# A change to a kernel

A Trainium2 kernel in raw Bass. Each change is traced through the code before it is run; then its result is given, and at the end why.

## The inputs

From the reference program:

~~~python
kernel_name = 'mk_audio_tower_d1_tok_aud1d512_r4_f5ffe8'
~~~

The reference program's inputs, by name, type and shape:

~~~text
x: float32 [64, 4000]
L0_attn_W_in: float32 [644, 128]
L0_attn_conv_w: float32 [384, 1, 4]
L0_attn_conv_b: float32 [384]
L0_attn_dt_bias: float32 [4]
L0_attn_A_log: float32 [4]
L0_attn_D: float32 [4]
L0_attn_norm_w: float32 [256]
L0_attn_W_out: float32 [128, 256]
L0_ffn_gate_w: float32 [128, 16]
L0_ffn_w1: float32 [16, 128, 512]
L0_ffn_b1: float32 [16, 512]
L0_ffn_w2: float32 [16, 512, 128]
L0_ffn_b2: float32 [16, 128]
L0_ffn_sw1: float32 [128, 512]
L0_ffn_sb1: float32 [512]
L0_ffn_sw2: float32 [512, 128]
L0_ffn_sb2: float32 [128]
~~~

## The kernel

This version passes the check below. Parts that the changes do not touch are left out, as marked.

~~~python
from contextlib import ExitStack
import numpy as np
import concourse.bass as bass
from concourse import mybir
F32 = mybir.dt.float32
F16 = mybir.dt.float16
BF16 = mybir.dt.bfloat16
I32 = mybir.dt.int32
U32 = mybir.dt.uint32
ALU = mybir.AluOpType
ACT = mybir.ActivationFunctionType
AX = mybir.AxisListType
B, S = 64, 33
HOP = 128
NBLK = S + 1
TOK = 3 * S
T = -(-B // 3)
PAIRS = T // 2
BANKS = -(-T // 4)
PAIR = 2 * TOK
NTOK = B * S
D, DIN, NST, NH, HD = 128, 256, 64, 4, 64
E, HID, HC = 16, 512, 4
CAP = NTOK // E
EPS = 1e-5
MAIN = 128
LEFT = CAP - MAIN
NL = E * LEFT
SLOTB = 16
SLOTA = -(-CAP // SLOTB)
ROW = D + E
GROUPS = 3
BIG = 4096.0
VALUE0 = T * TOK // 2
XCUT = ((0, 2), (2, 6), (6, 12), (12, 17), (17, 22))
AHEAD = 12
# ... lines 37 to 41 left out
DIGITS = 15
ABOVE = -280.5
ENOUGH = 8 * ABOVE + CAP - 0.5
WORK = 7500
QUARTER = E // 4
SEGC = 15
SEGS = -(-T * NH // SEGC)
def program(nc, a):
    ctx = ExitStack()
    with ctx:
        def sb(name, shape, dt=F32):
            return ctx.enter_context(nc.sbuf_tensor(name, shape, dt))
        def sem(name):
            return ctx.enter_context(nc.semaphore(name))
# ... lines 56 to 61 left out
        norm_w, conv_w, conv_b, d_col = cols[:, 0:2], cols[:, 2:14], cols[:, 14:17], cols[:, 17:19]
        rows = sb("rows", [TOK, 8])
        dt_bias, a_log = rows[:, 0:NH], rows[:, NH:2 * NH]
        tri = sb("tri", [TOK, TOK])
        seg = sb("seg", [TOK, TOK + S])
        later, upto = seg[:, 0:TOK], seg[:, TOK:TOK + S]
        ident = sb("ident", [128, 128])
        ones = sb("ones", [128, TOK])
        gate_w = sb("gate_w", [128, E])
        sw1 = sb("sw1", [128, HID])
        sw2 = sb("sw2", [128, HC, D])
        sb2 = sb("sb2", [TOK, D])
        biases = sb("biases", [128, HC + E * HC + E])
        sb1, b1, b2 = biases[:, 0:HC], biases[:, HC:HC + E * HC], biases[:, HC + E * HC:]
        w1 = sb("w1", [128, E, HID])
        w2 = sb("w2", [128, E, HC * D])
        consts = sb("consts", [128, 256 + 4 * (DIGITS + 1) + 5 * (DIGITS + 1) + 16 + T + QUARTER + NL + E + 4 + SLOTB + MAIN])
        at = 0
        def const(n):
            nonlocal at
            at += n
            return consts[:, at - n:at]
        same_e = const(128)
        below = const(128)
        digits = const(4 * (DIGITS + 1))
        digit_i = const(5 * (DIGITS + 1)).bitcast(I32).rearrange("p (m k) -> p m k", k=5)
        iota16 = const(16)
        value = const(T)
        diag = const(QUARTER)
        earlier = const(NL)
        own_e = const(E)
        valid = const(1)
        invalid = const(1)
        dummy = const(1)
        last_a = const(1)
        slide = const(SLOTB + MAIN)
        h = sb("h", [TOK, T, D])
        u = sb("u", [TOK, T, D])
        uT = sb("uT", [128, T * TOK])
        o = sb("o", [TOK, T, D + 1])
        table = sb("table", [TOK, T, ROW])
        stats = sb("stats", [TOK, T, 6])
        small = sb("small", [TOK, 8, T])
        nmean, rstd, s_sum, s_dif, s_sq, s_var, shift = (small[:, n, :] for n in range(7))
        zero = sb("zero", [128, D])
        half_neg = sb("half_neg", [TOK, T])
        share = sb("share", [128, 1])
        eps2 = sb("eps2", [TOK, 2])
        dtw = sb("dtw", [TOK, 6, T * NH])
        dt_x, dt_abs, dt_exp, dt_log, dt, decay = (dtw[:, n, :] for n in range(6))
        rms = sb("rms", [TOK, 2, T])
        exp_a = sb("exp_a", [TOK, NH])
        work = sb("work", [128, WORK])
        used = [0]
        def carve(p, *shape):
            n = int(np.prod(shape))
            used[0] += n
            assert used[0] <= WORK
            ap = work[0:p, used[0] - n:used[0]]
            names = "abcd"[:len(shape)]
            if len(shape) == 1:
                return ap
            return ap.rearrange(f"p ({' '.join(names)}) -> p {' '.join(names)}", **dict(zip(names[1:], shape[1:])))
        taps3 = carve(128, 3, PAIR)
        tap1 = carve(128, 3, PAIR)
        conv = carve(128, 3, PAIR)
        xs2 = carve(128, 2, 2, PAIR)
        bs = carve(NST, 2, PAIR)
        cs = carve(NST, 2, PAIR)
        zs = carve(128, 2, PAIR)
        xrow = carve(TOK, 2, DIN)
        g_tri = carve(TOK, 2, TOK)
        gm = carve(TOK, 2, NH, TOK)
        skip = carve(128, 2, 128)
        yg = carve(128, 2, 2, PAIR)
        ysq2 = carve(128, 2, PAIR)
        ysq = carve(128, PAIR)
        ysq_last = carve(128, 2, PAIR)
        samples = xT[:, :, :].rearrange("p k n -> p (k n)")
        decays = samples[0:TOK, 0:T * NH * S].rearrange("p (t n) -> p t n", n=S)
        spread = table[:, :, :].rearrange("p t c -> p (t c)")[:, 0:T * NH * S].rearrange("p (t n) -> p t n", n=S)
        used[0] = 0
        got = carve(128, E + 2, ROW)
        ys = carve(128, 4, D)
        yl = carve(NL, 2, D)
        hid = carve(128, 2, HC, PAIR)
        stage = carve(TOK, 2, 2, D)
        xe = xT[:, 0, 0:E * CAP].rearrange("p (e c) -> p e c", e=E)
        ye = uT[:, 0:E * CAP].rearrange("p (e c) -> p e c", e=E)
        mx = sb("mx", [TOK, T])
        den = sb("den", [TOK, T])
        rden = sb("rden", [TOK, T])
        ex = sb("ex", [TOK, T, E])
        prob = sb("prob", [TOK, 8 * GROUPS, E])
        pse = sb("pse", [128, GROUPS, TOK])
        hits = xT[:, 1, 0:2 * GROUPS * TOK].bitcast(F16)[:, 0:3 * GROUPS * TOK]\
            .rearrange("p (k g n) -> p k g n", k=3, g=GROUPS)
        cnt = sb("cnt", [128, 3], F16)
        met = sb("met", [128, 3])
        cand = sb("cand", [128, 5], I32)
        settled = sb("settled", [128, 5], I32)
        digit = sb("digit", [128, 1])
        digit_bits = sb("digit_bits", [128, 1], I32)
        same16 = sb("same16", [128, 128], F16)
        m6 = sb("m6", [128, 2, GROUPS, TOK])
        ge = sb("ge", [128, GROUPS, TOK])
        even = ge[:, :, :].bitcast(I32)
        signs = hits[:, 2, :, :]
        rank = sb("rank", [128, 2, GROUPS, TOK])
        tot = sb("tot", [128, 6])
        pre = sb("pre", [128, 6])
        off = sb("off", [128, 6])
        pos = sb("pos", [128, GROUPS, TOK])
        pos_i = sb("pos_i", [TOK, E, T], I32)
        pa_i = sb("pa_i", [TOK, E, T], I32)
        pb_i = sb("pb_i", [TOK, E, T], I32)
        pa_h = sb("pa_h", [TOK, E, T], F16)
        pb_h = sb("pb_h", [TOK, E, T], F16)
        iota_t = sb("iota_t", [TOK, SLOTB, T], F16)
        value16 = sb("value16", [TOK, T], F16)
        slide16 = sb("slide16", [128, SLOTB + MAIN], F16)
        sel16 = sb("sel16", [128, NL], F16)
        hotV = o[:, :, :].rearrange("p t c -> p (t c)")[:, 0:T * E * SLOTA // 2].bitcast(F16)\
            .rearrange("p (e n t) -> p e n t", e=E, n=SLOTA)
        hotA = xT[0:TOK, 1, 0:T * E * SLOTA // 2].bitcast(F16).rearrange("p (e n t) -> p e n t", e=E, n=SLOTA)
        hotB = u[:, :, :].rearrange("p t c -> p (t c)").bitcast(F16).rearrange("p (e n t) -> p e n t", e=E, n=SLOTB)
        dg = sb("dg", [QUARTER * SLOTA, 4, QUARTER, SLOTB], F16)
        dgl = sb("dgl", [QUARTER * SLOTA, NL], F16)
        idx = sb("idx", [128, E], U32)
        idx_l = sb("idx_l", [NL, 2], U32)
        idx_lf = sb("idx_lf", [NL, 1])
        idx_rowf = sb("idx_rowf", [NL, NL])
        eqm = sb("eqm", [NL, NL])
        eqe = sb("eqe", [NL, NL])
        dup = sb("dup", [NL, 4])
        idx_s = sb("idx_s", [NL, 1], U32)
        sc_l = sb("sc_l", [NL, E + 1])
        yel = sb("yel", [128, NL])
        ps = ctx.enter_context(nc.psum_tensor("ps", [128, 8, 512], F32))
        psf = ps[:, :, :].rearrange("p b n -> p (b n)")
        x_ld = {c: sem(f"x_ld{c}") for c, _ in XCUT}
        ld = {n: sem("ld_" + n) for n in (
            "wtok", "w_in", "cols", "rows", "tri", "seg", "ident", "w_out", "gate", "sw1", "sw2",
            "sb2", "biases", "w1", "w2", "consts")}
        h_mm, h_sb, st_a = sem("h_mm"), sem("h_sb"), sem("st_a")
        var_ok, pow_ok, u_ok, uT_mm, uT_sb = sem("var_ok"), sem("pow_ok"), sem("u_ok"), sem("uT_mm"), sem("uT_sb")
        dt_mm, dtx_ok, log_ok, dec_ok, spread_ok, seg_mm, seg_ok, lm_ok = (sem(n) for n in (
            "dt_mm", "dtx_ok", "log_ok", "dec_ok", "spread_ok", "seg_mm", "seg_ok", "lm_ok"))
        v_step, a_step, p_step = sem("v_step"), sem("a_step"), sem("p_step")
        ua_ok, u2a_ok, u2p_ok, shift_ok, mean_ok = (sem(n) for n in ("ua_ok", "u2a_ok", "u2p_ok", "shift_ok", "mean_ok"))
        prep_v, prep_p, exp_a_ok = sem("prep_v"), sem("prep_p"), sem("exp_a_ok")
        x_mm, bc_mm, z_mm, y_mm, xtr_mm, g_mm, o_mm = (sem(n) for n in (
            "x_mm", "bc_mm", "z_mm", "y_mm", "xtr_mm", "g_mm", "o_mm"))
        taps, gtri_ok, sq_ok, xrow_ok, o_sb = (sem(n) for n in (
            "taps", "gtri_ok", "sq_ok", "xrow_ok", "o_sb"))
        bc_ok, yg_ok, xs_ok, zs_ok, gm_ok, ysq_ok = (sem(n) for n in (
            "bc_ok", "yg_ok", "xs_ok", "zs_ok", "gm_ok", "ysq_ok"))
        conv_ok, tap1_zero, ysq_last_ok = sem("conv_ok"), sem("tap1_zero"), sem("ysq_last_ok")
        tap_v, tap0_ok, ms_ok, rms_ok = (sem(n) for n in ("tap_v", "tap0_ok", "ms_ok", "rms_ok"))
        h2_ok, st2_ok, u2_ok, u2T_mm, u2T_sb, hb_ok = (sem(n) for n in (
            "h2_ok", "st2_ok", "u2_ok", "u2T_mm", "u2T_sb", "hb_ok"))
        lg_mm, sm_v, sm_a, prob_ok, pT_mm, pT_sb, tab_st = (sem(n) for n in (
            "lg_mm", "sm_v", "sm_a", "prob_ok", "pT_mm", "pT_sb", "tab_st"))
        cmp_ok, sign_ok, even_ok, cnt_mm, srch_v, l1_mm, hid_ok, l2_mm, stg_ok = (sem(n) for n in (
            "cmp_ok", "sign_ok", "even_ok", "cnt_mm", "srch_v", "l1_mm", "hid_ok", "l2_mm", "stg_ok"))
        out_st = [sem("out_st0"), sem("out_st1")]
        tot_ok, off_mm, pos_ok, posT_mm, hot_ok, lst_mm = (sem(n) for n in (
            "tot_ok", "off_mm", "pos_ok", "posT_mm", "hot_ok", "lst_mm"))
        zero_ok, odd_st = sem("zero_ok"), sem("odd_st")
        added, joined = [sem("added0"), sem("added1")], sem("joined")
        hot_a = sem("hot_a")
        dg_ok, idx_mm, idx_ok, dgl_ok = sem("dg_ok"), sem("idx_mm"), sem("idx_ok"), sem("dgl_ok")
        left_idx_ok = sem("left_idx_ok")
        got_ld = [sem(f"got_ld{n}") for n in range(E + 2)]
        xe_mm, xe_sb, e1_mm, e1_ok, e2_mm, ye_ok, yt_mm, ys_ok = (sem(n) for n in (
            "xe_mm", "xe_sb", "e1_mm", "e1_ok", "e2_mm", "ye_ok", "yt_mm", "ys_ok"))
        yel_ok, left_ok, left_mm, dup_ok = sem("yel_ok"), sem("left_ok"), sem("left_mm"), sem("dup_ok")
        table_dram = nc.dram_tensor("table_dram", (T * TOK, ROW), F32).ap()
        out = a["out"]
        odd_dram = nc.dram_tensor("odd_dram", (NTOK, D), F32).ap()
        block = ctx.enter_context(nc.Block())
        def tile_of(ap, t, n=1):
            return ap[:, bass.ds(t * TOK, n * TOK)]
        def by_seq(ap):
            return ap.rearrange("p (s k) -> p s k", k=S)
        def pair(i):
            return not isinstance(i, int) or 0 <= i < PAIRS
        def steady(eng, block_):
            with eng.Fori(0, (PAIRS - 4) // 2) as r:
                for q in range(2):
                    block_(2 * r + (3 + q), (3 + q) % 2)
            for i in range(3 + 2 * ((PAIRS - 4) // 2), PAIRS + 2):
                block_(i, i % 2)
        def seg_part(c):
            return slice(c * SEGC, min((c + 1) * SEGC, T * NH))
        def seg_bank(c):
            return ps[0:TOK, (4, 7, 5)[c % 3], 0:S * (min((c + 1) * SEGC, T * NH) - c * SEGC)]
        def first_pair(i):
            return isinstance(i, int) and i == 0
        def last(i):
            return isinstance(i, int) and i == PAIRS - 1
        def ps_h(t, n=1):
            return psf[0:TOK, bass.ds(t * 128, n * 128)]
        XA, XB, BC = ps[:, 0, 0:PAIR], ps[:, 0, PAIR:2 * PAIR], ps[:, 1, 0:PAIR]
        Z = ps[:, 2, 0:2 * PAIR]
        G = ps[0:TOK, 3, 0:2 * TOK].rearrange("p (j k) -> p j k", j=2)
        Y = ps[:, 4:6, 0:PAIR]
        XR = ps[0:TOK, 6, :].rearrange("p (j c) -> p j c", j=2)
        O, O_last = (ps[0:TOK, b, 0:2 * (D + 1)].rearrange("p (j c) -> p j c", j=2) for b in (7, 5))
        @block.sync
        def _(sp):
            for dst, name, key in (
                    (wtok[:, :], "wtok", "wtok"), *((xT[:, :, c * TOK:n * TOK], c, n) for c, n in XCUT), (w_in[:, :], "w_in", "w_in"),
                    (ident[:, :], "ident", "ident"), (rows[:, :], "rows", "rows"), (tri[:, :], "tri", "tri"),
                    (seg[:, :], "seg", "seg"), (cols[:, :], "cols", "cols"),
                    (w_out_raw[:, :, :], "w_out", "w_out"), (gate_w[:, :], "gate_w", "gate"),
                    (consts[:, :], "consts", "consts"), (sw1[:, :], "sw1", "sw1"), (sw2[:, :, :], "sw2", "sw2"),
                    (sb2[:, :], "sb2", "sb2"), (biases[:, :], "biases", "biases"),
                    (w1[:, :, :], "w1", "w1"), (w2[:, :, :], "w2", "w2")):
                if isinstance(name, int):
                    sp.dma_start(dst, a["xT"][:, :, name * TOK:key * TOK]).then_inc(x_ld[name], 16)
                    continue
                sp.dma_start(dst, a[name]).then_inc(ld[key], 16)
            sp.wait_ge(zero_ok, 1)
            sp.dma_start(odd_dram.rearrange("(p r) c -> p r c", r=B // 2),
                         zero[0:NTOK // (B // 2), :].unsqueeze(1).broadcast_to([NTOK // (B // 2), B // 2, D])).then_inc(odd_st, 16)
            sp.wait_ge(prob_ok, 2)
            sp.dma_start(table_dram.rearrange("(t p) c -> p t c", p=TOK), table[:, :, :]).then_inc(tab_st, 16)
            with sp.Fori(0, PAIRS // 2) as i:
                for q in range(2):
                    sp.wait_ge(stg_ok, 2 * i + q + 1)
                    sp.dma_start(out[bass.ds((2 * i + q) * PAIR, PAIR), :].rearrange("(j p) c -> p j c", p=TOK),
                                 stage[:, q, :, :]).then_inc(out_st[q], 16)
            sp.wait_ge(stg_ok, PAIRS)
            sp.dma_start(out[(PAIRS - 1) * PAIR:NTOK - S, :], stage[:, 0, 0, :]).then_inc(out_st[0], 16)
            sp.dma_start(out[NTOK - S:NTOK, :], stage[0:S, 0, 1, :]).then_inc(out_st[0], 16)
        @block.tensor
        def _(pe):
            def project(p):
                if pair(p) and pair(p - 1):
                    pe.wait_ge(taps, 3 * p)
                if pair(p):
                    pe.matmul(BC, w_in[:, 512:640], tile_of(uT, 2 * p, 2), start=True, stop=True).then_inc(bc_mm, 1)
                    for dst, c in ((XA, 256), (XB, 384)):
                        mm = pe.matmul(dst, w_in[:, c:c + 128], tile_of(uT, 2 * p, 2), start=True, stop=True)
                    mm.then_inc(x_mm, 1)
            def block_mm(i, q):
                if pair(i):
                    if pair(i - 1):
                        pe.wait_ge(gtri_ok, i)
                    pe.wait_ge(bc_ok, i + 1)
                    for j in range(2):
                        mm = pe.matmul(G[:, j, :], bs[:, q, j * TOK:(j + 1) * TOK], cs[:, q, j * TOK:(j + 1) * TOK],
                                       start=True, stop=True)
                    mm.then_inc(g_mm, 1)
                project(i + 2)
                if pair(i):
                    pe.wait_ge(xs_ok, i + 1)
                    for j in range(2):
                        for c in range(2):
                            mm = pe.transpose(XR[:, j, c * 128:(c + 1) * 128], xs2[:, q, c, j * TOK:(j + 1) * TOK],
                                              ident[:, :])
                    mm.then_inc(xtr_mm, 1)
                    if pair(i - 1):
                        pe.wait_ge(zs_ok, i)
                    for c in range(2):
                        mm = pe.matmul(Z[:, c * PAIR:(c + 1) * PAIR], w_in[:, c * 128:(c + 1) * 128],
                                       tile_of(uT, 2 * i, 2), start=True, stop=True)
                    mm.then_inc(z_mm, 1)
                if pair(i):
                    if pair(i - 1):
                        pe.wait_ge(yg_ok, i)
                    else:
                        pe.wait_ge(seg_ok, SEGS)
                    for c in range(2):
                        pe.matmul(Y[:, c, :], skip[:, c, :], xs2[:, q, c, :], start=True, stop=False)
                if pair(i - 2):
                    pe.wait_ge(yg_ok, i - 1)
                    if last(i - 2):
                        pe.wait_ge(ysq_last_ok, 1)
                    else:
                        pe.wait_ge(ysq_ok, i - 1)
                    if pair(i - 3) and not last(i - 2):
                        pe.wait_ge(o_sb, i - 2)
                    o_ps = O_last if last(i - 2) else O
                    for j in range(2):
                        for c in range(2):
                            pe.matmul(o_ps[:, j, 0:D], yg[:, q, c, j * TOK:(j + 1) * TOK], w_out[:, c, :],
                                      start=(c == 0), stop=(c == 1))
                        if last(i - 2):
                            for c in range(2):
                                mm = pe.matmul(o_ps[:, j, D:D + 1], ysq_last[:, c, j * TOK:(j + 1) * TOK], share[:, :],
                                               start=(c == 0), stop=(c == 1))
                        else:
                            mm = pe.matmul(o_ps[:, j, D:D + 1], ysq[:, j * TOK:(j + 1) * TOK], share[:, :],
                                           start=True, stop=True)
                    mm.then_inc(o_mm, 1)
                if pair(i):
                    pe.wait_ge(gm_ok, i + 1)
                    pe.wait_ge(xrow_ok, i + 1)
                    for j in range(2):
                        for hh in range(NH):
                            mm = pe.matmul(Y[64 * (hh % 2):64 * (hh % 2) + 64, hh // 2, j * TOK:(j + 1) * TOK],
                                           xrow[:, j, hh * HD:(hh + 1) * HD], gm[:, j, hh, :], start=False, stop=(j == 1))
                    mm.then_inc(y_mm, 1)
            pe.wait_ge(ld["wtok"], 16)
            for t in range(T):
                if t in x_ld:
                    pe.wait_ge(x_ld[t], 16)
                for half in range(2):
                    mm = pe.matmul(ps_h(t), xT[:, half, t * TOK:(t + 1) * TOK], wtok[:, half * D:(half + 1) * D],
                                   start=(half == 0), stop=(half == 1))
                mm.then_inc(h_mm, 1)
            pe.wait_ge(ld["ident"], 16)
            def turn_tiles(t0, t1):
                for t in range(t0, t1):
                    pe.wait_ge(ua_ok if t % 2 else u_ok, t // 2 + 1)
                    pe.transpose(psf[:, t * 128:t * 128 + TOK], u[:, t, 0:D], ident[0:TOK, 0:TOK]).then_inc(uT_mm, 1)
            for k, (t0, t1) in enumerate(NORM1):
                pe.wait_ge(h_sb, -(-t1 // 4))
                turn_tiles(t0, t1)
                if k == 0:
                    pe.wait_ge(ld["w_in"], 16)
                    pe.wait_ge(uT_sb, 2)
                    project(0)
                for t in range(t0, t1):
                    pe.wait_ge(uT_sb, t // 4 + 1)
                    mm = pe.matmul(ps[0:TOK, 6, t * NH:(t + 1) * NH], tile_of(uT, t), w_in[:, 640:644],
                                   start=True, stop=True)
            mm.then_inc(dt_mm, 1)
            project(1)
            pe.wait_ge(dtx_ok, 1)
            pe.wait_ge(ld["seg"], 16)
            for c in range(SEGS):
                pe.wait_ge(spread_ok, c + 1)
                if c >= 3:
                    pe.wait_ge(seg_ok, c - 2)
                pe.matmul(seg_bank(c), later, spread[:, seg_part(c), :].rearrange("p t n -> p (t n)"),
                          start=True, stop=True).then_inc(seg_mm, 1)
            pe.wait_ge(prep_v, 1)
            for i in range(3):
                block_mm(i, i % 2)
            steady(pe, block_mm)
            def l1(p):
                for c in range(HC):
                    mm = pe.matmul(ps[:, 2 * (p % 2) + c // 2, (c % 2) * PAIR:(c % 2 + 1) * PAIR],
                                   sw1[:, c * 128:(c + 1) * 128], tile_of(uT, 2 * p, 2), start=True, stop=True)
                mm.then_inc(l1_mm, 1)
            def l2(p):
                pe.wait_ge(hid_ok, p + 1)
                if p >= 2:
                    pe.wait_ge(stg_ok, p - 1)
                for j in range(2):
                    for c in range(HC):
                        mm = pe.matmul(ps[0:TOK, 4 + p % 2, j * D:(j + 1) * D], hid[:, p % 2, c, j * TOK:(j + 1) * TOK],
                                       sw2[:, c, :], start=(c == 0), stop=(c == HC - 1))
                mm.then_inc(l2_mm, 1)
            pe.wait_ge(ld["gate"], 16)
            pe.wait_ge(zs_ok, PAIRS)
            pe.wait_ge(yg_ok, PAIRS)
            pe.wait_ge(ld["sw1"], 16)
            def turn2(t0, t1):
                for t in range(t0, t1):
                    if t in N2_V:
                        pe.wait_ge(u2_ok, N2_V.index(t) + 1)
                    elif t in N2_A:
                        pe.wait_ge(u2a_ok, N2_A.index(t) + 1)
                    else:
                        pe.wait_ge(u2p_ok, N2_P.index(t) + 1)
                    if t == 20:
                        pe.wait_ge(o_sb, PAIRS)
                    pe.transpose(psf[:, t * 128:t * 128 + TOK], table[:, t, 0:D], ident[0:TOK, 0:TOK]).then_inc(u2T_mm, 1)
            def logits(t0, t1):
                for t in range(t0, t1):
                    pe.wait_ge(u2T_sb, t // 4 + 1)
                    mm = pe.matmul(ps[0:TOK, 6, t * E:(t + 1) * E], tile_of(uT, t), gate_w[:, :], start=True, stop=True)
                return mm
            turn2(0, 8)
            logits(0, 4)
            turn2(8, 12)
            pe.wait_ge(u2T_sb, 2)
            l1(0)
            logits(4, 8)
            turn2(12, 16)
            logits(8, 16)
            turn2(16, T)
            logits(16, T).then_inc(lg_mm, 1)
            pe.wait_ge(prob_ok, 1)
            for g in range(GROUPS):
                mm = pe.transpose(ps[:, 7, g * TOK:(g + 1) * TOK],
                                  prob[:, 8 * g:8 * g + 8, :].rearrange("p t e -> p (t e)"), ident[0:TOK, 0:TOK])
            mm.then_inc(pT_mm, 1)
            l1(1)
            pe.wait_ge(ld["sw2"], 16)
            pe.wait_ge(prep_p, 9)
            pe.wait_ge(pT_sb, 1)
            for m in range(DIGITS):
                pe.wait_ge(cmp_ok, m + 1)
                pe.wait_ge(sign_ok, m + 1)
                pe.matmul(ps[:, 7, 0:3], same16[:, :], cnt[:, :], start=True, stop=True).then_inc(cnt_mm, 1)
                if m % 2:
                    l1(m // 2 + 2)
                else:
                    l2(m // 2)
            l1(9)
            pe.wait_ge(tot_ok, 1)
            pe.matmul(ps[:, 7, 0:6], same_e, pre[:, :], start=True, stop=False)
            pe.matmul(ps[:, 7, 0:6], below, tot[:, :], start=False, stop=True).then_inc(off_mm, 1)
# ... lines 470 to 476 left out
            def lists(k, t0, t1):
                es = slice(QUARTER * k, QUARTER * (k + 1))
                for t in range(t0, t1):
                    mm = pe.matmul(ps[0:QUARTER * SLOTA, 6 + k % 2, 0:QUARTER * SLOTB],
                                   hotV[:, es, :, t].rearrange("p e n -> p (e n)"),
                                   hotB[:, es, :, t].rearrange("p e n -> p (e n)"), start=(t == 0), stop=(t == T - 1))
                return mm
            def index_column(k):
                pe.wait_ge(dg_ok, k + 1)
                if k == 2:
                    pe.wait_ge(idx_ok, 1)
                if k == 3:
                    pe.wait_ge(left_idx_ok, 1)
                for b in range(SLOTB):
                    mm = pe.matmul(ps[:, 2 + k % 2, 0:QUARTER], slide16[0:QUARTER * SLOTA, SLOTB - b:SLOTB - b + MAIN],
                                   dg[:, k, :, b], start=(b == 0), stop=(b == SLOTB - 1))
                mm.then_inc(idx_mm, 1)
            def left_column(n):
                pe.wait_ge(dgl_ok, n)
                if n > 1:
                    pe.wait_ge(idx_ok, 3)
                rows_ = dgl[:, 0:n * NL // 2]
                mm = pe.matmul(ps[0:n * NL // 2, 4 - n, 16:17], rows_, sel16[0:QUARTER * SLOTA, 0:1], start=True, stop=True)
                if n > 1:
                    mm = pe.matmul(ps[0:NL, 4 - n, 32:32 + NL], sel16[0:QUARTER * SLOTA, :], rows_, start=True, stop=True)
                mm.then_inc(idx_mm, 1)
# ... lines 503 to 518 left out
            def first_left(n):
                pe.wait_ge(got_ld[E + n], 16)
                item = n * (E // 2 + 1)
                if n:
                    pe.wait_ge(xe_sb, item - 1)
                m = NL // 2 * (n + 1)
                pe.transpose(ps[:, 7 - item % 2, 0:m], got[0:m, E + n, 0:D], ident[0:m, 0:m]).then_inc(xe_mm, 1)
            def first(e):
                item = e + 1 + e // (E // 2)
                pe.wait_ge(got_ld[e], 16)
                if item >= 2:
                    pe.wait_ge(xe_sb, item - 1)
                pe.transpose(ps[:, 7 - item % 2, 128:256], got[:, e, 0:D], ident[:, :]).then_inc(xe_mm, 1)
            def layer1(e):
                pe.wait_ge(xe_sb, e + 2 + e // (E // 2))
                if e >= 2:
                    pe.wait_ge(e1_ok, e - 1)
                elif e:
                    pe.wait_ge(dup_ok, 1)
                b = 2 * (e % 2)
                for c in range(HC):
                    mm = pe.matmul(ps[:, b + c // 2, (c % 2) * CAP:(c % 2 + 1) * CAP], w1[:, e, c * 128:(c + 1) * 128],
                                   xe[:, e, :], start=True, stop=True)
                mm.then_inc(e1_mm, 1)
            def layer2(e):
                pe.wait_ge(e1_ok, e + 1)
                if e >= 2:
                    pe.wait_ge(ys_ok, e - 1)
                for c in range(HC):
                    mm = pe.matmul(ps[:, 4 + e % 2, 0:CAP], w2[:, e, c * D:(c + 1) * D], hid[:, e % 2, c, 0:CAP],
                                   start=(c == 0), stop=(c == HC - 1))
                mm.then_inc(e2_mm, 1)
            def turn(e):
                pe.wait_ge(ye_ok, e + 1)
                if e >= 2:
                    pe.wait_ge(ys_ok, e - 1)
                pe.transpose(ps[:, 4 + e % 2, 256:384], ye[:, e, 0:MAIN], ident[:, :]).then_inc(yt_mm, 1)
# ... lines 556 to 575 left out
        def _(act):
            def last_taps(p):
                if pair(p):
                    for mm_, cc in ((bc_mm, (2,)), (x_mm, (0, 1))):
                        act.wait_ge(mm_, p + 1)
                        if pair(p - 1):
                            act.wait_ge(conv_ok, 2 * p - (cc == (2,)))
                        for c in cc:
                            raw = (XA, XB, BC)[c]
# ... lines 585 to 589 left out
            def swish_bc(p, q):
                if pair(p):
                    act.wait_ge(conv_ok, 2 * p + 1)
                    if pair(p - 2):
                        act.wait_ge(g_mm, p - 1)
                    act.activation(bs[:, q, :], conv[0:NST, 2, :], ACT.Silu)
                    act.activation(cs[:, q, :], conv[NST:2 * NST, 2, :], ACT.Silu).then_inc(bc_ok, 1)
            def swish_x(p, q):
                if pair(p):
                    act.wait_ge(conv_ok, 2 * p + 2)
                    if pair(p - 2):
                        act.wait_ge(y_mm, p - 1)
                    act.activation(xs2[:, q, :, :], conv[:, 0:2, :], ACT.Silu).then_inc(xs_ok, 1)
            def block_act(i, q, part=None):
                swish_bc(i + 1, 1 - q)
                last_taps(i + 2)
                if pair(i):
                    act.wait_ge(xtr_mm, i + 1)
                    if pair(i - 1):
                        act.wait_ge(y_mm, i)
                    act.activation(xrow[:, :, :], XR, ACT.Copy).then_inc(xrow_ok, 1)
                swish_x(i + 1, 1 - q)
                if pair(i):
                    act.wait_ge(z_mm, i + 1)
                    if pair(i - 1):
                        act.wait_ge(yg_ok, i)
                    act.activation(zs[:, :, :].rearrange("p c n -> p (c n)"), Z, ACT.Silu).then_inc(zs_ok, 1)
                if pair(i - 1) and not last(i - 1):
                    act.wait_ge(yg_ok, i)
                    if pair(i - 2):
                        act.wait_ge(ysq_ok, i - 1)
                    act.activation(ysq2[:, :, :], yg[:, 1 - q, :, :], ACT.Square).then_inc(sq_ok, 1)
                if part is not None:
                    part()
                if pair(i - 2):
                    act.wait_ge(o_mm, i - 1)
                    act.activation(o[:, bass.ds(2 * (i - 2), 2), :], O_last if last(i - 2) else O, ACT.Copy)\
                       .then_inc(o_sb, 1)
            act.wait_ge(p_step, 1)
            act.activation(zs[0:TOK, 0, 0:T], half_neg[:, :], ACT.Silu).then_inc(a_step, 1)
            def keep_h(g):
                n = min(4, T - 4 * g)
                act.wait_ge(h_mm, 4 * g + n)
                act.activation(h[:, 4 * g:4 * g + n, :].rearrange("p t c -> p (t c)"), ps_h(4 * g, n), ACT.Copy)\
                   .then_inc(h_sb, 1)
            def normalise(t0, t1, src, dst, ok):
                for t in range(t0 + 1, t1, 2):
                    act.activation(dst[:, t, 0:D], src[:, t, :], ACT.Identity, scale=rstd[:, t:t + 1],
                                   bias=shift[:, t:t + 1]).then_inc(ok, 1)
            def keep_turned(g, turned, kept):
                n = min(4, T - 4 * g)
                act.wait_ge(turned, 4 * g + n)
                act.activation(tile_of(uT, 4 * g, n).rearrange("p (t c) -> p t c", t=n),
                               psf[:, g * 512:g * 512 + n * 128].rearrange("p (t c) -> p t c", t=n)[:, :, 0:TOK],
                               ACT.Copy).then_inc(kept, 1)
            for g in range(4):
                keep_h(g)
            act.wait_ge(shift_ok, 1)
            normalise(*NORM1[0], h, u, ua_ok)
            for g in range(4, BANKS):
                keep_h(g)
            for g in range(2):
                keep_turned(g, uT_mm, uT_sb)
            act.wait_ge(shift_ok, 2)
            normalise(*NORM1[1], h, u, ua_ok)
            act.wait_ge(ld["cols"], 16)
            last_taps(0)
            for g in range(2, 4):
                keep_turned(g, uT_mm, uT_sb)
            act.wait_ge(shift_ok, 3)
            normalise(*NORM1[2], h, u, ua_ok)
            for g in range(4, BANKS):
                keep_turned(g, uT_mm, uT_sb)
            swish_bc(0, 0)
            swish_x(0, 0)
            act.wait_ge(ld["rows"], 16)
            act.wait_ge(a_step, 1)
            act.activation(zs[:, 0, 0:1], ident[:, 0:1], ACT.Ln, bias=1.0).then_inc(a_step, 1)
            act.activation(exp_a[:, :], a_log, ACT.Exp).then_inc(exp_a_ok, 1)
            act.wait_ge(dtx_ok, 1)
            act.activation(dt_abs, dt_x, ACT.Abs).then_inc(a_step, 1)
            act.wait_ge(a_step, 3)
            act.activation(dt_exp, dt_abs, ACT.Exp, scale=-1.0).then_inc(a_step, 1)
            act.wait_ge(a_step, 4)
            act.activation(dt_log, dt_exp, ACT.Ln, bias=1.0).then_inc(log_ok, 1)
            last_taps(1)
            for c in range(SEGS):
                act.wait_ge(seg_mm, c + 1)
                act.activation(decays[:, seg_part(c), :].rearrange("p t n -> p (t n)"), seg_bank(c), ACT.Exp)\
                   .then_inc(seg_ok, 1)
            def norm2(tiles):
                for t in tiles:
                    act.wait_ge(shift_ok, 4 + sum(t >= t1 for _, t1 in NORM2))
                    act.activation(table[:, t, 0:D], h[:, t, :], ACT.Identity, scale=rstd[:, t:t + 1],
                                   bias=shift[:, t:t + 1]).then_inc(u2a_ok, 1)
            for i in range(3):
                block_act(i, i % 2)
            with act.Fori(0, (PAIRS - 4) // 2) as r:
                for q in range(2):
                    block_act(2 * r + (3 + q), (3 + q) % 2)
            block_act(PAIRS - 2, (PAIRS - 2) % 2)
            block_act(PAIRS - 1, (PAIRS - 1) % 2, lambda: norm2((0, 1)))
            block_act(PAIRS, PAIRS % 2, lambda: norm2((2, 3, 4, 5)))
            block_act(PAIRS + 1, (PAIRS + 1) % 2, lambda: norm2((6,)))
            norm2((7,))
            keep_turned(0, u2T_mm, u2T_sb)
            keep_turned(1, u2T_mm, u2T_sb)
            norm2((13, 14, 15))
            keep_turned(2, u2T_mm, u2T_sb)
            keep_turned(3, u2T_mm, u2T_sb)
            norm2((17, 19, 21))
            keep_turned(4, u2T_mm, u2T_sb)
            keep_turned(5, u2T_mm, u2T_sb)
            act.wait_ge(sm_v, 1)
            act.activation(ex[:, :, :], prob[:, 0:T, :], ACT.Exp).then_inc(sm_a, 1)
            act.wait_ge(ld["biases"], 16)
            def gelu(p, part):
                act.wait_ge(l1_mm, p + 1)
                q = p % 2
                for c in part:
                    g_ = act.activation(hid[:, q, c, :], ps[:, 2 * q + c // 2, (c % 2) * PAIR:(c % 2 + 1) * PAIR],
                                        ACT.Gelu_apprx_tanh, bias=sb1[:, c:c + 1])
                if HC - 1 in part:
                    g_.then_inc(hid_ok, 1)
            act.activation(hid[:, 0, 0, 0:1], ident[:, 0:1], ACT.Gelu_apprx_tanh).then_inc(a_step, 1)
            act.wait_ge(a_step, 5)
            gelu(0, (0, 1, 2, 3))
            act.wait_ge(even_ok, 1)
            for m in range(DIGITS):
                act.wait_ge(srch_v, 4 * m + 1)
                with nc.allow_low_precision(reason="whole numbers up to 297"):
                    act.activation(signs, ge[:, :, :], ACT.Sign, bias=cand[:, 4:5].bitcast(F32),
                                   accum_out=cnt[:, 1:2]).then_inc(sign_ok, 1)
                gelu(m // 2 + 1, (0, 1) if m % 2 == 0 else (2, 3))
            gelu(8, (2, 3))
            gelu(9, (0, 1, 2, 3))
            gelu(10, (0, 1, 2, 3))
            act.wait_ge(ld["consts"], 16)
            for k in range(4):
                act.wait_ge(lst_mm, k + 1)
                for e in range(QUARTER):
                    dg_ = act.activation(dg[:, k, e, :], ps[0:QUARTER * SLOTA, 6 + k % 2, e * SLOTB:(e + 1) * SLOTB],
                                         ACT.Copy, scale=diag[0:QUARTER * SLOTA, e:e + 1])
                dg_.then_inc(dg_ok, 1)
            act.wait_ge(l2_mm, PAIRS)
            for e in range(E):
                act.wait_ge(e1_mm, e + 1)
                if e >= 2:
                    act.wait_ge(e2_mm, e - 1)
                b = 2 * (e % 2)
                for c in range(HC):
                    g_ = act.activation(hid[:, e % 2, c, 0:CAP], ps[:, b + c // 2, (c % 2) * CAP:(c % 2 + 1) * CAP],
                                        ACT.Gelu_apprx_tanh, bias=b1[:, e * HC + c:e * HC + c + 1])
                g_.then_inc(e1_ok, 1)
        @block.gpsimd
        def _(pool):
            pool.memset(half_neg[:, :], -0.5).then_inc(p_step, 1)
            pool.memset(zero[:, :], 0.0).then_inc(zero_ok, 1)
            pool.memset(ones[:, :], 1.0).then_inc(prep_p, 1)
            pool.memset(share[:, :], 1.0 / DIN).then_inc(prep_p, 1)
            pool.memset(eps2[:, :], EPS).then_inc(prep_p, 1)
            pool.memset(prob[:, :, :], -1.0).then_inc(prep_p, 1)
            pool.memset(by_seq(tap1[:, :, :].rearrange("p c n -> p (c n)"))[:, :, 0:1], 0.0).then_inc(tap1_zero, 1)
            pool.wait_ge(p_step, 1)
            def root(k, t0, t1):
                pool.wait_ge(var_ok, k)
                pool.tensor_tensor(rstd[:, t0:t1], s_var[:, t0:t1], half_neg[:, t0:t1], ALU.pow).then_inc(pow_ok, 1)
                pool.wait_ge(mean_ok, k)
                pool.wait_ge(pow_ok, k)
                pool.tensor_tensor(shift[:, t0:t1], nmean[:, t0:t1], rstd[:, t0:t1], ALU.mult).then_inc(shift_ok, 1)
            def norm2(tiles):
                for t in tiles:
                    pool.tensor_scalar(table[:, t, 0:D], h[:, t, :], nmean[:, t:t + 1], rstd[:, t:t + 1],
                                       ALU.add, ALU.mult).then_inc(u2p_ok, 1)
            root(1, *NORM1[0])
            root(2, *NORM1[1])
            root(3, *NORM1[2])
            pool.wait_ge(ld["cols"], 16)
            pool.wait_ge(ld["w_out"], 16)
            for c in range(2):
                pool.tensor_scalar(w_out[:, c, :], w_out_raw[:, c, :], norm_w[:, c:c + 1], None, ALU.mult)
            pool.wait_ge(ld["ident"], 16)
            for c in range(2):
                wo = pool.tensor_scalar(skip[:, c, :], ident[:, :], d_col[:, c:c + 1], None, ALU.mult)
            wo.then_inc(prep_v, 1)
            def last_add(p, k):
                if pair(p):
                    cc = (slice(2, 3), slice(0, 2))[k]
                    pool.wait_ge(taps, 3 * p + (1, 3)[k])
                    if pair(p - 1):
                        pool.wait_ge((bc_ok, xs_ok)[k], p)
                    pool.tensor_tensor(conv[:, cc, :], taps3[:, cc, :], tap1[:, cc, :], ALU.add).then_inc(conv_ok, 1)
            pool.wait_ge(tap1_zero, 1)
            last_add(0, 0)
            last_add(0, 1)
            def scale_decays(p):
                if pair(p):
                    pool.wait_ge(seg_ok, min((8 * p + 7) // SEGC + 1, SEGS) if isinstance(p, int) else SEGS)
                    part = decays[:, bass.ds(2 * NH * p, 2 * NH), :]
                    pool.tensor_tensor(part, part, dt[:, bass.ds(2 * NH * p, 2 * NH)].unsqueeze(2)
                                       .broadcast_to([TOK, 2 * NH, S]), ALU.mult).then_inc(lm_ok, 1)
            def block_pool(i, q, part=None):
                scale_decays(i + 1)
                if pair(i - 3):
                    pool.wait_ge(o_sb, i - 2)
                    ms, rs = (rms[:, k, bass.ds(2 * (i - 3), 2)] for k in range(2))
                    pool.tensor_tensor(ms, o[:, bass.ds(2 * (i - 3), 2), D], eps2[:, :], ALU.add)\
                        .then_inc(ms_ok, 1)
                    pool.wait_ge(ms_ok, i - 2)
                    pool.tensor_tensor(rs, ms, half_neg[:, 0:2], ALU.pow).then_inc(rms_ok, 1)
                last_add(i + 2, 0)
                if part is not None:
                    part()
                if pair(i - 1) and not last(i - 1):
                    pool.wait_ge(sq_ok, i)
                    if pair(i - 2):
                        pool.wait_ge(o_mm, i - 1)
                    pool.tensor_tensor(ysq[:, :], ysq2[:, 0, :], ysq2[:, 1, :], ALU.add).then_inc(ysq_ok, 1)
                last_add(i + 2, 1)
            last_add(1, 0)
            last_add(1, 1)
            scale_decays(0)
            pool.wait_ge(prep_p, 3)
            for i in range(3):
                block_pool(i, i % 2)
            with pool.Fori(0, (PAIRS - 4) // 2) as r:
                for q in range(2):
                    block_pool(2 * r + (3 + q), (3 + q) % 2)
            block_pool(PAIRS - 2, (PAIRS - 2) % 2, lambda: root(4, *NORM2[0]))
            block_pool(PAIRS - 1, (PAIRS - 1) % 2, lambda: norm2((10,)))
# ... lines 820 to 838 left out
            def fetch(e):
                pool.wait_ge(idx_ok, e // QUARTER + 1)
                pool.indirect_dma_start(got[:, e, :], None, table_dram, bass.IndirectOffsetOnAxis(idx[:, e:e + 1], 0))\
                    .then_inc(got_ld[e], 16)
            def fetch_left(n):
                pool.wait_ge(left_idx_ok, n + 1)
                m = NL // 2 * (n + 1)
                pool.indirect_dma_start(got[0:m, E + n, :], None, table_dram, bass.IndirectOffsetOnAxis(idx_l[0:m, n:n + 1], 0))\
                    .then_inc(got_ld[E + n], 16)
# ... lines 848 to 873 left out
        def _(dve):
            done = [0]
            def chain(ins):
                done[0] += 1
                ins.then_inc(v_step, 1)
                dve.wait_ge(v_step, done[0])
            def earlier_taps(p):
                if pair(p):
                    for n in range(2, 4):
                        for k, c in enumerate((2, 0, 1)):
                            if n == 2:
                                dve.wait_ge(tap0_ok, 2 * p + 1 + (k > 0))
                            else:
                                dve.wait_ge(tap_v, 3 * p + k + 1)
                            dst, src = by_seq(taps3[:, c, :]), by_seq((XA, XB, BC)[c])
                            dve.scalar_tensor_tensor(dst[:, :, n:S], src[:, :, 0:S - n],
                                                     conv_w[:, 4 * c + 3 - n:4 * c + 4 - n], dst[:, :, n:S],
                                                     ALU.mult, ALU.add).then_inc(tap_v if n < 3 else taps, 1)
            def block_dve(i, q, part=None):
# ... lines 893 to 896 left out
                if pair(i - 1):
# ... lines 898 to 902 left out
                    if last(i - 1):
                        dve.wait_ge(yg_ok, PAIRS)
                        dve.tensor_tensor(ysq_last[:, :, :], yg[:, 1 - q, :, :], yg[:, 1 - q, :, :], ALU.mult)\
                           .then_inc(ysq_last_ok, 1)
                if pair(i):
                    dve.wait_ge(lm_ok, i + 1)
# ... lines 909 to 928 left out
            def variance(t0, t1):
                me, qe, mo, qo = (stats[:, t0:t1, k] for k in (1, 2, 4, 5))
                m_, s_, d_, q_, v_ = (ap[:, t0:t1] for ap in (nmean, s_sum, s_dif, s_sq, s_var))
                dve.tensor_tensor(d_, me, mo, ALU.subtract)
                dve.tensor_tensor(q_, qe, qo, ALU.add)
                chain(dve.tensor_tensor(s_, me, mo, ALU.add))
                dve.tensor_scalar(q_, q_, 1.0 / D, EPS, ALU.mult, ALU.add)
                dve.tensor_scalar(m_, s_, -0.5, None, ALU.mult).then_inc(mean_ok, 1)
                chain(dve.scalar_tensor_tensor(d_, d_, 0.25, d_, ALU.mult, ALU.mult))
                dve.tensor_tensor(v_, q_, d_, ALU.add).then_inc(var_ok, 1)
            def normalise(k, tiles, src, dst, ok):
                dve.wait_ge(pow_ok, k)
                dve.wait_ge(mean_ok, k)
                for t in tiles:
                    dve.tensor_scalar(dst[:, t, 0:D], src[:, t, :], nmean[:, t:t + 1], rstd[:, t:t + 1],
                                      ALU.add, ALU.mult).then_inc(ok, 1)
# ... lines 945 to 978 left out
            def variance2(t0, t1):
                dve.wait_ge(st2_ok, t1)
                variance(t0, t1)
# ... lines 982 to 1007 left out
            def add_rows(p):
                dve.wait_ge(l2_mm, p + 1)
                if p >= 2:
                    dve.wait_ge(out_st[p % 2], 16 * (p // 2))
                dve.tensor_tensor(stage[:, p % 2, :, :].rearrange("p j c -> p (j c)"), ps[0:TOK, 4 + p % 2, 0:2 * D],
                                  h[:, 2 * p:2 * p + 2, :].rearrange("p j c -> p (j c)"), ALU.add).then_inc(stg_ok, 1)
# ... lines 1014 to 1071 left out
            def hot_quarter(k):
                es = slice(QUARTER * k, QUARTER * (k + 1))
                hot = lambda ap, n: ap[:, es, :].unsqueeze(2).broadcast_to([TOK, QUARTER, n, T])
                number = lambda n: iota_t[:, 0:n, :].unsqueeze(1).broadcast_to([TOK, QUARTER, n, T])
                dve.tensor_tensor(hotA[:, es, :, :], hot(pa_h, SLOTA), number(SLOTA), ALU.is_equal).then_inc(hot_a, 1)
                dve.tensor_tensor(hotB[:, es, :, :], hot(pb_h, SLOTB), number(SLOTB), ALU.is_equal)
                dve.wait_ge(hot_a, k + 1)
                dve.tensor_tensor(hotV[:, es, :, :].rearrange("p e n t -> p (e n) t"),
                                  hotA[:, es, :, :].rearrange("p e n t -> p (e n) t"),
                                  value16[:, :].unsqueeze(1).broadcast_to([TOK, QUARTER * SLOTA, T]), ALU.mult)\
                    .then_inc(hot_ok, 1)
            def quarter_index(k):
                dve.wait_ge(idx_mm, k + 1 + (k >= 2))
                dve.tensor_scalar(idx[:, QUARTER * k:QUARTER * (k + 1)], ps[:, 2 + k % 2, 0:QUARTER], float(VALUE0), None,
                                  ALU.add).then_inc(idx_ok, 1)
            def left_values(n):
                dve.wait_ge(dg_ok, 2 * n + 2)
                dve.tensor_copy(dgl[:, :].rearrange("p (k e r) -> p k e r", k=4, e=QUARTER)[:, 2 * n:2 * n + 2, :, :],
                                dg[:, 2 * n:2 * n + 2, :, 0:LEFT]).then_inc(dgl_ok, 1)
            def left_index(n):
                dve.wait_ge(idx_mm, 3 * n + 3)
                m = NL // 2 * (n + 1)
                dve.tensor_scalar(idx_l[0:m, n:n + 1], ps[0:m, 3 - n, 16:17], float(VALUE0), None, ALU.add)\
                    .then_inc(left_idx_ok, 1)
# ... lines 1096 to 1116 left out
            def take_left(n):
                item, half = n * (E // 2 + 1), NL // 2
                dve.wait_ge(xe_mm, item + 1)
                dve.tensor_copy(xe[:, n * E // 2:(n + 1) * E // 2, MAIN:CAP],
                                ps[:, 7 - item % 2, n * half:(n + 1) * half].rearrange("p (e r) -> p e r", e=E // 2))\
                    .then_inc(xe_sb, 1)
            def take(e):
                item = e + 1 + e // (E // 2)
                dve.wait_ge(xe_mm, item + 1)
                dve.tensor_copy(xe[:, e, 0:MAIN], ps[:, 7 - item % 2, 128:256]).then_inc(xe_sb, 1)
            def bias2(e):
                dve.wait_ge(e2_mm, e + 1)
                dve.tensor_scalar(ye[:, e, :], ps[:, 4 + e % 2, 0:CAP], b2[:, e:e + 1], None, ALU.add).then_inc(ye_ok, 1)
            def scale(e):
                dve.wait_ge(yt_mm, e + 1)
                if e >= 4:
                    dve.wait_ge(added[e % 2], 16 * (e // 2 - 1))
                dve.tensor_scalar(ys[:, e % 4, :], ps[:, 4 + e % 2, 256:384], got[:, e, D + e:D + e + 1], None,
                                  ALU.mult).then_inc(ys_ok, 1)
# ... lines 1136 to 1158 left out
def constants():
# ... lines 1160 to 1166 left out
    same = (q[:, None] % E == q[None, :] % E)
# ... lines 1168 to 1171 left out
    parts = [
        same, below,
        np.tile([k * 4.0 ** (DIGITS - 1 - m) if m < DIGITS else 0.0 for m in range(DIGITS + 1) for k in range(4)], (128, 1)),
        np.tile(np.array(patterns, np.uint32).view(np.float32).reshape(1, -1), (128, 1)),
        np.tile(np.arange(16.0), (128, 1)),
# ... lines 1177 to 1191 left out
def layout(i):
# ... lines 1193 to 1199 left out
    return {
# ... lines 1201 to 1203 left out
        "rows": np.tile(np.concatenate([i["L0_attn_dt_bias"], i["L0_attn_A_log"]]), (TOK, 1)),
# ... lines 1205 to 1208 left out
        "sb2": np.tile(i["L0_ffn_sb2"], (TOK, 1)),
# ... lines 1210 to 1214 left out
def kernel(**inputs):
    import concourse.bacc as bacc
    from concourse.bass_utils import run_bass_kernel_spmd
    nc = bacc.Bacc("TRN2", target_bir_lowering=False, num_devices=1)
    arrays = layout({k: np.asarray(v) for k, v in inputs.items()}) | constants()
    arrays = {k: np.ascontiguousarray(v) for k, v in arrays.items()}
    aps = {k: nc.dram_tensor("in_" + k, v.shape, F32, kind="ExternalInput").ap() for k, v in arrays.items()}
    aps["out"] = nc.dram_tensor("out_rows", (NTOK + NL, D), F32, kind="ExternalOutput").ap()
    program(nc, aps)
    r = run_bass_kernel_spmd(nc, [{"in_" + k: v for k, v in arrays.items()}], core_ids=[0])
    return r.results[0]["out_rows"][:NTOK].reshape(B, S, D)
~~~

## The check

Each version is built for the chip and then run in the instruction-level simulator with its race detector on. The run must end, and the outputs must be finite and agree with the reference within bounds. A version can fail by a data race, a semaphore race, a deadlock, NaN or inf, wrong values, a read of memory that it has not written, or a refusal by the build. The simulator fills memory that was never written with NaN and refuses most reads of bytes that still belong to an earlier tile.

## Change 1, to the kernel above

~~~diff
--- before.py
+++ after.py
@@ -126,8 +126,9 @@
         tap1 = carve(128, 3, PAIR)
         conv = carve(128, 3, PAIR)
         xs2 = carve(128, 2, 2, PAIR)
-        bs = carve(NST, 2, PAIR)
-        cs = carve(NST, 2, PAIR)
+        bc_all = carve(128, 2, 2, PAIR)
+        bs_all, cs_all = bc_all[:, 0, :, :], bc_all[:, 1, :, :]
+        bs, cs = bs_all[0:NST, :, :], cs_all[0:NST, :, :]
         zs = carve(128, 2, PAIR)
         xrow = carve(TOK, 2, DIN)
         g_tri = carve(TOK, 2, TOK)
@@ -216,7 +217,7 @@
             "taps", "gtri_ok", "sq_ok", "xrow_ok", "o_sb"))
         bc_ok, yg_ok, xs_ok, zs_ok, gm_ok, ysq_ok = (sem(n) for n in (
             "bc_ok", "yg_ok", "xs_ok", "zs_ok", "gm_ok", "ysq_ok"))
-        conv_ok, tap1_zero, ysq_last_ok = sem("conv_ok"), sem("tap1_zero"), sem("ysq_last_ok")
+        conv_ok, tap1_zero, bc_zero, ysq_last_ok = (sem(n) for n in ("conv_ok", "tap1_zero", "bc_zero", "ysq_last_ok"))
         tap_v, tap0_ok, ms_ok, rms_ok = (sem(n) for n in ("tap_v", "tap0_ok", "ms_ok", "rms_ok"))
         h2_ok, st2_ok, u2_ok, u2T_mm, u2T_sb, hb_ok = (sem(n) for n in (
             "h2_ok", "st2_ok", "u2_ok", "u2T_mm", "u2T_sb", "hb_ok"))
@@ -311,7 +312,7 @@
                         pe.wait_ge(gtri_ok, i)
                     pe.wait_ge(bc_ok, i + 1)
                     for j in range(2):
-                        mm = pe.matmul(G[:, j, :], bs[:, q, j * TOK:(j + 1) * TOK], cs[:, q, j * TOK:(j + 1) * TOK],
+                        mm = pe.matmul(G[:, j, :], bs_all[:, q, j * TOK:(j + 1) * TOK], cs_all[:, q, j * TOK:(j + 1) * TOK],
                                        start=True, stop=True)
                     mm.then_inc(g_mm, 1)
                 project(i + 2)
@@ -660,6 +661,7 @@
             normalise(*NORM1[2], h, u, ua_ok)
             for g in range(4, BANKS):
                 keep_turned(g, uT_mm, uT_sb)
+            act.wait_ge(bc_zero, 1)
             swish_bc(0, 0)
             swish_x(0, 0)
             act.wait_ge(ld["rows"], 16)
@@ -749,6 +751,7 @@
             pool.memset(share[:, :], 1.0 / DIN).then_inc(prep_p, 1)
             pool.memset(eps2[:, :], EPS).then_inc(prep_p, 1)
             pool.memset(prob[:, :, :], -1.0).then_inc(prep_p, 1)
+            pool.memset(bc_all[:, :, :, :], 0.0).then_inc(bc_zero, 1)
             pool.memset(by_seq(tap1[:, :, :].rearrange("p c n -> p (c n)"))[:, :, 0:1], 0.0).then_inc(tap1_zero, 1)
             pool.wait_ge(p_step, 1)
             def root(k, t0, t1):
~~~

### Trace

1. Hunks in order.
 - Carve: `bs` and `cs`, each `[NST, 2, PAIR]`, become lower-half views of `bc_all` `[128, 2, 2, PAIR]`, with the full views `bs_all` and `cs_all`.
 - Semaphores: `bc_zero` is added and the tuple is rewritten.
 - TensorE: the G matmul (PSUM bank 3) takes `bs_all`/`cs_all`, so its contraction grows from 64 to 128 partitions.
 - ScalarE: `act.wait_ge(bc_zero, 1)` comes before `swish_bc(0, 0)`.
 - GpSimd: a memset of `bc_all` increments `bc_zero`.

2. Does the carve shift anything? TOK = 99, PAIR = 198. Before, `bs` took 396 columns and `cs` 396, together 792. Now 2*2*198 = 792. Offsets: taps3 0, tap1 594, conv 1188, xs2 1782, bc_all 2574 to 3366, zs 3366. Index 0 of the first dim is 2574..2969 and index 1 is 2970..3365, the former places of `bs` and `cs`. Later carves and the WORK total stay put, because `used[0] += n` ignores the partition count.

3. Are the views legal? `bs_all[0:NST, :, :]` starts at partition 0 and has shape [64, 2, 198], so `bs[:, q, :]` in `swish_bc` is [64, 198] as before. The four-dim memset operand goes to SBUF in F32, which GpSimd can write.

4. Can a contraction of 128 change G? Both operands use partitions 0..127 and 99 columns, so the array is 128 x 99 with output `G[:, j, :]` at 99 partitions. j = 0 writes columns 0..98 and j = 1 columns 99..197 of bank 3, each with `start=True, stop=True`. The output shape is unchanged, so the written-bit region is also unchanged. Rows 64..127 contribute 0 * 0. The values agree provided that those rows really hold zero.

5. Who writes rows 64..127 before the first read? Only `pool.memset(bc_all[:, :, :, :], 0.0)`, covering both q slots of both halves. ScalarE writes `bs`, `cs` in rows 0..63 only; its source `conv[NST:2 * NST, 2, :]` is in the upper half, but its destination is not. The early ScalarE write `zs[0:TOK, 0, 0:T]` begins at column 3366, one past the end.

6. Is memset to matmul ordered? The memset completes, `bc_zero` = 1, ScalarE passes its wait, and `swish_bc(0, 0)` ends with `.then_inc(bc_ok, 1)`. Block 0 on TensorE waits `bc_ok` >= 1. For i = 1 the q = 1 slot is filled by `swish_bc(1, 0+1)` and TensorE waits >= 2; i = 5 waits >= 6; i = 10 waits >= 11. Every read is behind the first increment, hence behind the memset.

7. Could the memset overwrite a ScalarE result in rows 0..63? The first ScalarE write there is `swish_bc(0, 0)`, directly after the new wait; `last_taps(0)` earlier uses tap buffers (partly left out), and nothing printed puts `bs` or `cs` there. This write-after-write is closed by `act.wait_ge(bc_zero, 1)`.

8. Can the new wait hang? The memset is in GpSimd's opening run of memsets, ahead of `pool.wait_ge(p_step, 1)`, and waits for nothing. One increment, one wait, no clear: there is no semaphore race either. `prep_p` counts do not move.

9. Neighbours on GpSimd: the following memset writes tap1 (594..1187), disjoint. No printed GpSimd instruction reads `bc_all`, so the unsynchronised Q7 cores, which the Trainium skill's GPSIMD reference warns of, have no reader to catch here.

10. Slot reuse: `swish_bc(p)` waits `g_mm` >= p - 1 for p >= 2, so the matmul on the same q is complete, as its reads now also cover the constant rows. Those rows are not rewritten inside the loop.

11. Later overlays on columns 2574..3365: `got` ends at 2592, `ys` is 2592..3103, `yl` 3104..3359, and `hid` starts at 3360, crossing the last six `cs` columns. Do new upper-row reads race with them? The first ScalarE `hid` write follows `block_act(PAIRS + 1)`, and ScalarE has by then waited `o_mm` and `u2T_mm`, which TensorE raises after all G matmuls in program order. The same chain covers the memset. `got`, `ys` and `yl` come later still, in the expert phase.

12. Semaphores: the printed list adds up to about 145 and grows by one, against the 256 on the core, of which some are reserved.

13. Weighing: no fault was found. The riskiest new access is TensorE reading rows 64..127, which only GpSimd wrote; `act.wait_ge(bc_zero, 1)` before the first `bc_ok` increment closes it. The unseen lines of `block_dve` and `last_taps` remain unread. The forecast is a pass.

Verdict before the run: it passes the check (chance of passing: 93 in 100).

### Result

The version passed the check. It also gave the right result on a Trainium2 chip.

## Why change 1 passed

A near version failed with a data race:

~~~text
RaceCondition: Serialization hazard (Pool instruction with Q7 core 4 writing SBUF partitions 64-79 then Pool instruction with Q7 core 0 writing SBUF partitions 64-79): the earlier instruction is Pool instruction #10 and engine Pool is only synchronized with Pool instructions through #4 when the current instruction issues; two Q7 cores both reading, or both writing, the same 16 SBUF partitions at the same time can corrupt data and hang the Pool engine (seen on trn2 hardware). Make the Pool engine wait for the earlier instruction's completion before it issues the current one.
Earlier instruction:
[cut]
~~~

From that version to this one:

~~~diff
--- before.py
+++ after.py
@@ -127,6 +127,6 @@
         conv = carve(128, 3, PAIR)
         xs2 = carve(128, 2, 2, PAIR)
-        bs_all = carve(128, 2, PAIR)
-        cs_all = carve(128, 2, PAIR)
+        bc_all = carve(128, 2, 2, PAIR)
+        bs_all, cs_all = bc_all[:, 0, :, :], bc_all[:, 1, :, :]
         bs, cs = bs_all[0:NST, :, :], cs_all[0:NST, :, :]
         zs = carve(128, 2, PAIR)
@@ -401,5 +401,4 @@
                           start=True, stop=True).then_inc(seg_mm, 1)
             pe.wait_ge(prep_v, 1)
-            pe.wait_ge(bc_zero, 2)
             for i in range(3):
                 block_mm(i, i % 2)
@@ -663,4 +662,5 @@
             for g in range(4, BANKS):
                 keep_turned(g, uT_mm, uT_sb)
+            act.wait_ge(bc_zero, 1)
             swish_bc(0, 0)
             swish_x(0, 0)
@@ -752,6 +752,5 @@
             pool.memset(eps2[:, :], EPS).then_inc(prep_p, 1)
             pool.memset(prob[:, :, :], -1.0).then_inc(prep_p, 1)
-            for half in (bs_all, cs_all):
-                pool.memset(half[NST:2 * NST, :, :], 0.0).then_inc(bc_zero, 1)
+            pool.memset(bc_all[:, :, :, :], 0.0).then_inc(bc_zero, 1)
             pool.memset(by_seq(tap1[:, :, :].rearrange("p c n -> p (c n)"))[:, :, 0:1], 0.0).then_inc(tap1_zero, 1)
             pool.wait_ge(p_step, 1)
~~~

The easiest place to break is the new GpSimd memset among memsets that no wait separates. The rule comes from the message: two Q7 cores writing the same 16 partitions at once can corrupt data and hang the engine, whatever the columns. Cores are counted from the operand's start partition.

The near version wrote `pool.memset(half[NST:2 * NST, :, :], 0.0)`, starting at partition 64, so core 0 served 64-79. An earlier start-0 memset gives 64-79 to core 4. The message names exactly this pair of cores. The earlier one is likely `pool.memset(prob[:, :, :], -1.0)`, over 99 partitions. The first wait, `pool.wait_ge(p_step, 1)`, stands after all of them.

`pool.memset(bc_all[:, :, :, :], 0.0)` starts at partition 0, like its neighbours, so each 16-partition group stays with one core throughout. The price is that it also zeroes rows 0..63, which `swish_bc(0, 0)` fills. `act.wait_ge(bc_zero, 1)` orders the zeroing before that write and, through `bc_ok`, before the first G matmul. That version without this wait was not run.

The trace in hindsight. Steps 5 to 7 carry the data argument: one memset covers all 128 rows, the ScalarE wait follows it, and `bc_ok` carries the order to TensorE. Step 9 is incomplete. It tested the neighbours by column range and looked only for a reader, while the near version failed on two writers of partitions 64-79; what closes this is that the memsets all start at partition 0, which no step states. Step 7 leaned partly on the left-out lines of `last_taps`, and step 13 left `block_dve` open; the simulator pass and the right result on the chip met no fault in those paths. The recount gives 144 printed semaphores before the change and 145 after, so step 12 stands.

To carry over. When a Pool compute instruction is added beside others with no wait between them, compare start partitions, not just addresses: different starts can put two Q7 cores on the same 16 partitions. If the write is widened to start at 0, check that the writer of the added rows waits for it.
